# MoE expert loop: new order of the two expert pairs and the shared expert within a group, with new PSUM bank assignments and a new order of accumulating adds

A Trainium2 kernel in raw Bass, reviewed for correctness before it was run.

## The reference

~~~python
import numpy as np
import jax
import jax.numpy as jnp
def _softmax(x, axis=-1):
    return jax.nn.softmax(x, axis=axis)
def _gelu(x):
    return jax.nn.gelu(x, approximate=True)
def _silu(x):
    return jax.nn.silu(x)
def _sigmoid(x):
    return jax.nn.sigmoid(x)
def _layernorm(x, axis=-1, eps=1e-05):
    m = jnp.mean(x, axis=axis, keepdims=True)
    v = jnp.var(x, axis=axis, keepdims=True)
    return (x - m) / jnp.sqrt(v + eps)
def _scatter_add(tgt, idx, src, axis=0):
    return tgt.at[idx].add(src)
def _segment_sum(src, seg, n):
    return jax.ops.segment_sum(src, seg, n)
kernel_name = 'mk_seq_preln_d1_jaxref_r4_f49497'
def setup_inputs(seed: int=0):
    np.random.seed(seed)
    _w = jnp.asarray
    def _L0_attn_setup():
        import jax, jax.numpy as jnp
        import numpy as np
        D_MODEL = 512
        GN_EPS = 1e-05
        key = jax.random.key(seed)
        ks = jax.random.split(key, 6)
        B, T, D = (4, 512, D_MODEL)
        s = 1.0 / np.sqrt(D)
        return {'x': jax.random.normal(ks[0], (B, T, D), dtype=jnp.float32), 'Wr': jax.random.normal(ks[1], (D, D), dtype=jnp.float32) * s, 'Wk': jax.random.normal(ks[2], (D, D), dtype=jnp.float32) * s, 'Wv': jax.random.normal(ks[3], (D, D), dtype=jnp.float32) * s, 'Wo': jax.random.normal(ks[4], (D, D), dtype=jnp.float32) * s, 'decay': jnp.ones((D,), dtype=jnp.float32) * 0.99, 'gn_weight': jnp.ones((D,), dtype=jnp.float32), 'gn_bias': jnp.zeros((D,), dtype=jnp.float32)}
    _L0_attn_in = _L0_attn_setup()
    def _L0_ffn_setup():
        import jax, jax.numpy as jnp
        import numpy as np
        E = 64
        K = 4
        H = 512
        I = 384
        C = 64
        B, S = (1, 512)
        key = jax.random.key(seed)
        ks = jax.random.split(key, 8)
        sh = 1.0 / np.sqrt(H).astype(np.float32)
        si = 1.0 / np.sqrt(I).astype(np.float32)
        return {'x': jax.random.normal(ks[0], (B, S, H), jnp.float32), 'w_router': jax.random.normal(ks[1], (E, H), jnp.float32) * sh, 'w_gate': jax.random.normal(ks[2], (E, H, I), jnp.float32) * sh, 'w_up': jax.random.normal(ks[3], (E, H, I), jnp.float32) * sh, 'w_down': jax.random.normal(ks[4], (E, I, H), jnp.float32) * si, 'w_sh_gate': jax.random.normal(ks[5], (H, I), jnp.float32) * sh, 'w_sh_up': jax.random.normal(ks[6], (H, I), jnp.float32) * sh, 'w_sh_down': jax.random.normal(ks[7], (I, H), jnp.float32) * si}
    _L0_ffn_in = _L0_ffn_setup()
    _d = {'L0_attn_x': _L0_attn_in['x'], 'L0_attn_Wr': _L0_attn_in['Wr'], 'L0_attn_Wk': _L0_attn_in['Wk'], 'L0_attn_Wv': _L0_attn_in['Wv'], 'L0_attn_Wo': _L0_attn_in['Wo'], 'L0_attn_decay': _L0_attn_in['decay'], 'L0_attn_gn_weight': _L0_attn_in['gn_weight'], 'L0_attn_gn_bias': _L0_attn_in['gn_bias'], 'L0_ffn_w_router': _L0_ffn_in['w_router'], 'L0_ffn_w_gate': _L0_ffn_in['w_gate'], 'L0_ffn_w_up': _L0_ffn_in['w_up'], 'L0_ffn_w_down': _L0_ffn_in['w_down'], 'L0_ffn_w_sh_gate': _L0_ffn_in['w_sh_gate'], 'L0_ffn_w_sh_up': _L0_ffn_in['w_sh_up'], 'L0_ffn_w_sh_down': _L0_ffn_in['w_sh_down']}
    _x0 = _d['L0_attn_x']
    _d['L0_attn_x'] = jax.random.normal(jax.random.fold_in(jax.random.key(seed), 1), (2, 1024, 512), dtype=_x0.dtype)
    del _x0
    return _d
def reference(L0_attn_x, L0_attn_Wr, L0_attn_Wk, L0_attn_Wv, L0_attn_Wo, L0_attn_decay, L0_attn_gn_weight, L0_attn_gn_bias, L0_ffn_w_router, L0_ffn_w_gate, L0_ffn_w_up, L0_ffn_w_down, L0_ffn_w_sh_gate, L0_ffn_w_sh_up, L0_ffn_w_sh_down):
    def _L0_attn_ref(x, Wr, Wk, Wv, Wo, decay, gn_weight, gn_bias):
        import jax, jax.numpy as jnp
        import numpy as np
        D_MODEL = 512
        GN_EPS = 1e-05
        B, T, D = x.shape
        r = jax.nn.sigmoid(jnp.einsum('btd,ed->bte', x, Wr))
        k = jnp.einsum('btd,ed->bte', x, Wk)
        v = jnp.einsum('btd,ed->bte', x, Wv)
        d = jax.nn.sigmoid(decay)
        log_decay = jnp.log(jnp.clip(d, 1e-07, None))
        pos = jnp.arange(T, dtype=x.dtype)
        scale = jnp.exp(pos[:, None] * log_decay[None, :])
        scaled = k * v / jnp.clip(scale, 1e-10, None)[None]
        state = jnp.cumsum(scaled, axis=1) * scale[None]
        out = r * state
        mean = jnp.mean(out, axis=(1, 2), keepdims=True)
        var = jnp.mean(jnp.square(out - mean), axis=(1, 2), keepdims=True)
        normed = (out - mean) * jax.lax.rsqrt(var + GN_EPS)
        normed = normed * gn_weight + gn_bias
        return jnp.einsum('btd,ed->bte', normed, Wo)
    def _L0_ffn_ref(x, w_router, w_gate, w_up, w_down, w_sh_gate, w_sh_up, w_sh_down):
        import jax, jax.numpy as jnp
        import numpy as np
        E = 64
        K = 4
        H = 512
        I = 384
        C = 64
        B, S = (1, 512)
        b, s, h = x.shape
        xf = x.reshape(-1, h)
        T = xf.shape[0]
        P = T * K
        logits = xf @ w_router.T
        top_vals, top_idx = jax.lax.top_k(logits, K)
        w_tok = jax.nn.softmax(top_vals.astype(jnp.float32), axis=-1)
        e_flat = top_idx.reshape(-1)
        tok_flat = jnp.repeat(jnp.arange(T), K)
        w_flat = w_tok.reshape(-1)
        order = jnp.argsort(e_flat)
        tok_s = tok_flat[order]
        w_s = w_flat[order]
        counts = jnp.zeros((E,), jnp.int32).at[e_flat].add(1)
        offsets = jnp.cumsum(counts) - counts
        pos = offsets[:, None] + jnp.arange(C)[None, :]
        valid = jnp.arange(C)[None, :] < counts[:, None]
        pos_c = jnp.clip(pos, 0, P - 1)
        tok_ec = tok_s[pos_c]
        w_ec = jnp.where(valid, w_s[pos_c], 0.0)
        x_ec = xf[tok_ec]
        g = jax.nn.silu(jnp.einsum('ech,ehi->eci', x_ec, w_gate))
        u = jnp.einsum('ech,ehi->eci', x_ec, w_up)
        y = jnp.einsum('eci,eih->ech', g * u, w_down)
        contrib = (y * w_ec[..., None]).reshape(-1, h)
        combined = jnp.zeros_like(xf).at[tok_ec.reshape(-1)].add(contrib)
        sg = jax.nn.silu(xf @ w_sh_gate)
        su = xf @ w_sh_up
        combined = combined + sg * su @ w_sh_down
        return combined.reshape(b, s, h)
    x = L0_attn_x
    x = x + _L0_attn_ref(_layernorm(x, axis=-1), L0_attn_Wr, L0_attn_Wk, L0_attn_Wv, L0_attn_Wo, L0_attn_decay, L0_attn_gn_weight, L0_attn_gn_bias)
    x = x + _L0_ffn_ref(_layernorm(x, axis=-1), L0_ffn_w_router, L0_ffn_w_gate, L0_ffn_w_up, L0_ffn_w_down, L0_ffn_w_sh_gate, L0_ffn_w_sh_up, L0_ffn_w_sh_down)
    return x
_drawn_inputs = setup_inputs
def setup_inputs(seed=0):
    import zlib
    import numpy as np
    out = dict(_drawn_inputs(seed))
    spreads = {'L0_attn_decay': (0.9900000095367432, 0.2),
     'L0_attn_gn_weight': (1.0, 0.2),
     'L0_attn_gn_bias': (0.0, 0.1)}
    factors = {}
    for name, (base, spread) in spreads.items():
        noise = np.random.default_rng([zlib.crc32(name.encode()), seed]).standard_normal(out[name].shape)
        drawn = base * np.exp(spread * noise) if base else spread * noise
        out[name] = jnp.asarray(drawn.astype(out[name].dtype))
    for name, factor in factors.items():
        out[name] = (out[name] * factor).astype(out[name].dtype)
    return out
~~~

## The kernel before

This version passed the check below.

Parts that the change does not touch are left out, as marked.

~~~python
from contextlib import ExitStack
import concourse.bass as bass
from concourse import mybir
F32 = mybir.dt.float32
F32R = mybir.dt.float32r
U32 = mybir.dt.uint32
I32 = mybir.dt.int32
ALU = mybir.AluOpType
ACT = mybir.ActivationFunctionType
AX = mybir.AxisListType
P = 128
SEQS, T, D = 2, 1024, 512
TOKENS = SEQS * T
KC = D // P
TILES = T // P
HALF = 512
STEPS = KC * T // HALF
E, TOPK, I, C = 64, 4, 384, 64
IC = I // P
ROW = D + E
LN_EPS = 1e-5
SENTINEL, TAKEN = -3.0e38, -3.3e38
NORMS = 2 * TILES + 1
MEMBER = 4096.0
GROUPS = E // 4
W = KC * I
PIECES = 2
ADD = 16
ADDS = 5 * ADD
def moe_block(nc, x, wr, wk, wv, wo, decay, gn_w, gn_b, w_router, w_gate, w_up, w_down,
              sh_gate, sh_up, sh_down, out):
    xw_dram = nc.dram_tensor("xw_dram", [TOKENS, ROW], F32, kind="Internal").ap()
    xt_dram = nc.dram_tensor("xt_dram", [TOKENS // P, P, D], F32, kind="Internal").ap()
    with ExitStack() as ctx:
        def sem(name):
            return ctx.enter_context(nc.semaphore(name))
        def sem2(name):
            return [sem(f"{name}{u}") for u in range(2)]
        bank = [ctx.enter_context(nc.psum_tensor(f"bank{i}", [P, 512], F32)) for i in range(8)]
# ... lines 40 to 44 left out
        def room(size):
            at = top[0]
            top[0] += size
            return at
        def tile(name, shape, dt=F32, at=None):
            size = 4
            for n in shape[1:]:
# ... lines 52 to 69 left out
        RING = 4
# ... lines 71 to 137 left out
        ctx.enter_context(nc.sbuf_tensor("arena", [P, (arena_end - nc.sbuf_base + 3) // 4], F32))
# ... lines 139 to 146 left out
        def chunk(ap, c, n=KC):
            return ap.rearrange("p (m c) -> p c m", c=n)[:, c, :]
        def need(eng, s, v):
            if not isinstance(v, int) or v > 0:
                eng.wait_ge(s, v)
# ... lines 152 to 207 left out
        class Steps:
            def __init__(self, eng, s):
                self.eng, self.s, self.base, self.n = eng, s, 0, 0
            def then(self, ins, apart=False):
                self.n += 1
                ins.then_inc(self.s, 1)
                self.eng.wait_ge(self.s, self.base + self.n)
                if apart:
# ... lines 216 to 220 left out
        def _(sp):
# ... lines 222 to 228 left out
            def load_matrix(j, r, u, k):
                wait((g_ready, u_ready, d_ready)[k][1 - u], j - 1 + u)
                m = j * 6 + (u * 3 + k)
                for n in range(2 * PIECES):
# ... lines 233 to 240 left out
            def load_shared_tile(j):
                wait(u_ready[2], j)
                sp.dma_start(xS[:, :, :].rearrange("p c t -> p (c t)"),
                             xt_dram[bass.ds(j, 1)].rearrange("a p n -> (a p) n")).then_inc(xS_full, 16)
            for n in range(2):
                load_x(n, xin_place)
# ... lines 247 to 257 left out
            for n in range(6, TILES + 2):
                sp.wait_ge(xn_ready, n - 6 + 1 if n < TILES else n - TILES + 5)
                load_x(n, xin_place)
            sp.wait_ge(xn_ready, TILES)
# ... lines 262 to 302 left out
        def _(pool):
# ... lines 304 to 327 left out
            def scale_step(s):
# ... lines 329 to 332 left out
                if b == 0:
                    pool.wait_ge(inv_ready, s + 1)
                pool.tensor_tensor(v_sb[u][:, :], v_sb[u][:, :], inv[:, c, t], ALU.mult).then_inc(vscaled, 1)
                pool.wait_ge(sig_done, s + 1)
                pool.tensor_tensor(r_sb[u][:, :], r_sb[u][:, :], scale[:, c, t], ALU.mult).then_inc(rscaled, 1)
            def out_low(s):
                u, c, h = s % 2, s % KC, s % STEPS // KC
# ... lines 340 to 343 left out
            def add_row(n):
# ... lines 345 to 347 left out
                pool.wait_ge(full, value)
                pool.tensor_tensor(x2[n][:, :], x2[n][:, :], row[:, :], ALU.add).then_inc(xrow_done, 1)
            def store_weights(b):
                pool.wait_ge(wgt_ready, b + 1)
# ... lines 352 to 376 left out
                scale_step(s)
                if s > STEPS:
                    out_low(s - 1)
                if s == STEPS + 4:
                    store_weights(0)
            out_low(2 * STEPS - 1)
            powers(1)
            add_row(TILES)
            add_row(TILES + 1)
            for n in range(TILES, 2 * TILES):
                powers(1)
                if n + 2 < 2 * TILES:
                    add_row(n + 2)
            store_weights(1)
            def gather(j, u):
                need(pool, xg_turned[u], j)
                need(pool, wcol_ready[u], j)
                seq.then(pool.tensor_copy(gidx[u][:, :], pair_idx[:, bass.ds(j * 2 + u, 1)]), apart=True)
                pool.indirect_dma_start(out=xg[u][:, :], out_offset=None, in_=xw_dram[:, :],
                                        in_offset=bass.IndirectOffsetOnAxis(ap=gidx[u][:, :], axis=0),
                                        ).then_inc(xg_full[u], 16)
            def add_group(j):
                n = 0
                for u in range(2):
                    for e, (y, ready) in enumerate(((yA, yA_ready), (yB, yB_ready))):
                        pool.wait_ge(ready[u], j + 1)
                        seq.then(pool.tensor_copy(sidx[e][:, :], idx[0:C, bass.ds(j * 4 + u * 2 + e, 1)]), apart=True)
                        need(pool, added, j * ADDS + n * ADD)
                        pool.nop(nofuse=True)
                        pool.indirect_dma_start(out=out[:, :],
                                                out_offset=bass.IndirectOffsetOnAxis(ap=sidx[e][:, :], axis=0),
                                                in_=y[u][:, :], in_offset=None,
                                                compute_op=ALU.add).then_inc(added, ADD)
                        n += 1
                pool.wait_ge(yS_ready, j + 1)
                pool.wait_ge(added, j * ADDS + n * ADD)
                pool.dma_start(out[bass.ds(j * P, P), :], yS[:, :], accum_op=ALU.add).then_inc(added, ADD)
            for i in range(4):
                pool.wait_ge(x2_stored[i], 16 * SEQS * TILES // 4)
                pool.wait_ge(xw_stored[i], 16 * SEQS * TILES // 4)
            pool.wait_ge(wgt_stored, 16 * SEQS)
            pool.wait_ge(idx_ready, 3)
            for u in range(2):
                gather(0, u)
            for u in range(2):
                gather(1, u)
            add_group(0)
            before = seq.n
            with pool.Fori(1, GROUPS - 1) as j:
                seq.loop(j - 1, 6, before)
                for u in range(2):
                    gather(j + 1, u)
                add_group(j)
            seq.base, seq.n = 0, before + 6 * (GROUPS - 2)
            add_group(GROUPS - 1)
            pool.wait_ge(added, GROUPS * ADDS)
        @block.scalar
        def _(act):
            def turned_x(n):
                bank_n = n % 2 if n < TILES else 1
                act.wait_ge(xn_turned, n + 1)
                if n == TILES:
                    act.wait_ge(k_ready, STEPS)
                i = n % TILES
                act.activation(x_hi[:, :, i * P:(i + 1) * P], ps_t[bank_n][:, :].rearrange("p (c t) -> p c t", c=KC),
                               ACT.Copy).then_inc(xhi_ready, 1)
            def step(s):
                u = s % 2
                act.wait_ge(r_ready, s + 1)
                need(act, outlo_done, s - 1)
                need(act, stat_done, s - 1)
                if s == STEPS:
                    act.wait_ge(logit_ready, TILES)
# ... lines 450 to 452 left out
                act.wait_ge(v_ready, s + 1)
                need(act, kv_done, s - 1)
                if s == STEPS:
                    act.wait_ge(xw_turned, TILES)
                    for i in range(4):
                        act.wait_ge(xw_stored[i], 16 * TILES // 4)
                act.activation(v_sb[u][:, :], ps_v[u][:, :], ACT.Copy).then_inc(vcopy_done, 1)
            def out_high(s):
                u, c, h = s % 2, s % KC, s % STEPS // KC
# ... lines 462 to 464 left out
                if s == STEPS:
                    act.wait_ge(y_ready, TILES)
                act.activation(out_hi[:, c, h * HALF:(h + 1) * HALF], r_sb[u][:, :], ACT.Copy).then_inc(outhi_done, 1)
            def turned_xw(n):
                b = n // TILES
# ... lines 470 to 475 left out
                if n % TILES == 0:
                    act.wait_ge(outlo_done, (b + 1) * STEPS)
                last = n - (2 if n < TILES else 4)
                if 0 <= last and not TILES <= n < TILES + 4:
                    act.wait_ge(logit_ready, last + 1)
                    act.wait_ge(xwT_stored[last % 4], 16 * (last // 4 + 1))
                act.activation(xwT[n][:, :, :], ps_t[n % 2 if b else 0][:, :].rearrange("p (c t) -> p c t", c=KC),
                               ACT.Copy).then_inc(xwT_ready, 1)
                act.wait_ge(xwT_ready, n + 1)
                act.dma_start(xt_dram[n], xwT[n][:, :, :].rearrange("p c t -> p (c t)")).then_inc(xwT_stored[n % 4], 16)
# ... lines 486 to 494 left out
            for c in range(KC):
                act.activation(scale[:, c, :], pos_i[:, :], ACT.Exp, scale=dec[:, 3, c:c + 1]).then_inc(setup, 1)
            for n in range(4):
                turned_x(n)
                if n < 3:
                    act.wait_ge(raw_in[n], 16)
                    act.activation(w_hi[n][:, :, :], raw[n][:, :, :], ACT.Copy).then_inc(hi_ready, 1)
            for c in range(KC):
                act.wait_ge(power_ready, c + 1)
                act.activation(inv[:, c, :], inv[:, c, :], ACT.Exp).then_inc(inv_made, 1)
            act.wait_ge(rows_ready, 1)
            act.activation(row_w[:, :], ps_r[1][:, :], ACT.Copy).then_inc(rows_copied, 1)
            act.wait_ge(rows_ready, 2)
            act.activation(row_b[:, :], ps_v[1][:, :], ACT.Copy).then_inc(rows_copied, 1)
            act.wait_ge(vectors_in, 16 * 2)
            act.wait_ge(raw_in[3], 16)
            for c in range(KC):
                act.activation(wo_hi[:, c, :], raw[3][:, c, :], ACT.Copy, scale=gnw_sb[:, c:c + 1]).then_inc(wo_hi_ready, 1)
            for s in range(STEPS):
                step(s)
# ... lines 515 to 520 left out
            for i in range(TILES):
                if i + 1 < TILES:
                    turned_x(TILES + 1 + i)
                turned_xw(i)
            for s in range(STEPS, 2 * STEPS):
                step(s)
                if s > STEPS:
                    out_high(s - 1)
                if s == STEPS + 1:
                    exponentials(0)
            out_high(2 * STEPS - 1)
            for n in range(TILES, 2 * TILES):
                turned_xw(n)
            exponentials(1)
            def turned_tokens(j, u):
                act.wait_ge(xg_turned[u], j + 1)
                need(act, u_ready[u], j)
                act.activation(xT[u][:, :, :], ps_xt[:, :].rearrange("p (c t) -> p c t", c=KC),
                               ACT.Copy).then_inc(xT_ready[u], 1)
            def group(j, last=False):
                def silu(n, u):
                    act.wait_ge(g_ready[n], j + 1)
                    need(act, gu_ready[n], j)
                    act.activation(sg[n][:, :], ps_g[u][:, 0:I], ACT.Silu).then_inc(sg_ready[n], 1)
                silu(0, 0)
                silu(1, 1)
                silu(2, 0)
                for u in range(2):
                    act.wait_ge(d_ready[u], j + 1)
                    act.wait_ge(wcol_ready[u], j + 1)
                    need(act, added, (j - 1) * ADDS + (2 * u + 1) * ADD)
                    act.activation(yA[u][:, :], ps_d[u][0:C, :], ACT.Copy, scale=wcol[u][0:C, :]).then_inc(yA_ready[u], 1)
                if not last:
                    turned_tokens(j + 1, 0)
                act.wait_ge(d_ready[2], j + 1)
                need(act, added, (j - 1) * ADDS + ADDS)
                act.activation(yS[:, :], ps_d[0][:, :], ACT.Copy).then_inc(yS_ready, 1)
                if not last:
                    turned_tokens(j + 1, 1)
            for u in range(2):
                turned_tokens(0, u)
            group(0)
            with act.Fori(1, GROUPS - 1) as j:
                group(j)
            group(GROUPS - 1, last=True)
        @block.vector
        def _(dve):
            seq = Steps(dve, dve_seq)
            norms = [0, 0]
            def give_variance(var):
                dve.tensor_scalar(var_eps[norms[0] % 4][:, :], var, LN_EPS, None, ALU.add).then_inc(var_ready, 1)
                norms[0] += 1
            def take_power():
                norms[1] += 1
                dve.wait_ge(rstd_ready, norms[1])
                return rstd[(norms[1] - 1) % 4]
            def row_stats(src):
                u = norms[0] % 4
                seq.then(dve.bn_stats(stats[:, :], src[:, :]))
                seq.then(dve.bn_aggr(mv[u][:, :], stats[:, :]))
                give_variance(mv[u][:, 1:2])
            def normalise(src, dst):
                u = norms[1] % 4
                r = take_power()
                return dve.tensor_scalar(dst[:, :], src[:, :], mv[u][:, 0:1], r[:, :], ALU.subtract, ALU.mult)
            def x_stats(n):
                x_tile, full, value = xin_place(n)
                dve.wait_ge(full, value)
                row_stats(x_tile)
            def x_norm(n):
                need(dve, xn_turned, n - 1)
                normalise(xin_place(n)[0], xn[n % 2]).then_inc(xn_ready, 1)
            def x_low(n):
                bank_n = n % 2 if n < TILES else 1
                i = n % TILES
                dve.wait_ge(xhi_ready, n + 1)
                if n == TILES:
                    dve.wait_ge(k_ready, STEPS)
                for k in range(KC):
                    t = slice(i * P, (i + 1) * P)
                    ins = dve.tensor_tensor(x_lo[k][:, t], ps_t[bank_n][:, k * P:(k + 1) * P],
                                            x_hi[:, k, t].bitcast(F32), ALU.subtract)
                ins.then_inc(xlo_ready, 1)
            def invert(s):
                c, h = s % KC, s // KC
                t = slice(h * HALF, (h + 1) * HALF)
                dve.tensor_scalar(inv[:, c, t], inv[:, c, t], 1e10, None, ALU.min).then_inc(inv_ready, 1)
            def step(s):
                u, c, h = s % 2, s % KC, s % STEPS // KC
                dve.wait_ge(k_ready, s + 1)
                dve.wait_ge(vscaled, s + 1)
                dve.tensor_tensor(kv[:, :], ps_k[u][:, :], v_sb[u][:, :], ALU.mult).then_inc(kv_done, 1)
                dve.wait_ge(kv_done, s + 1)
                seq.then(dve.tensor_tensor_scan(state[u][:, :], ones[:, :].to_broadcast([P, HALF]), kv[:, :],
                                                0.0 if h == 0 else carry[:, c:c + 1], ALU.mult, ALU.add))
                if h == 0:
                    seq.then(dve.tensor_copy(carry[:, c:c + 1], state[u][:, HALF - 1:HALF]))
                dve.wait_ge(rscaled, s + 1)
                dve.tensor_tensor(r_sb[u][:, :], state[u][:, :], r_sb[u][:, :], ALU.mult).then_inc(out_done, 1)
                dve.wait_ge(out_done, s + 1)
                dve.bn_stats(gstats[:, s % STEPS, :], r_sb[u][:, :]).then_inc(stat_done, 1)
# ... lines 622 to 625 left out
            def partition_variance(b):
# ... lines 627 to 630 left out
                dve.scalar_tensor_tensor(out=gtmp[:, 2:3], in0=gtmp[:, 1:2], scalar=gtmp[:, 1:2], in1=gmv[:, 1:2],
                                         op0=ALU.mult, op1=ALU.add).then_inc(gpart_ready, 1)
            def sequence_variance(b):
                dve.wait_ge(gmean_ready, 2 * b + 2)
# ... lines 635 to 642 left out
            def residual(n):
                dve.wait_ge(y_ready, n + 1)
                dve.wait_ge(xrow_done, n + 1)
                dve.scalar_tensor_tensor(out=x2[n][:, :], in0=ps_y[n % 4][:, :], scalar=grstd[:, :], in1=x2[n][:, :],
                                         op0=ALU.mult, op1=ALU.add).then_inc(x2_done, 1)
                dve.wait_ge(x2_done, n + 1)
                row_stats(x2[n])
# ... lines 650 to 657 left out
            def route(b):
# ... lines 659 to 673 left out
                dve.wait_ge(dve_seq, seq.n)
                dve.tensor_scalar(mask[:, :, :], logits[:, :, 0:E], TAKEN, None, ALU.is_equal).then_inc(mask_ready, 1)
                seq.then(dve.memset(logits[:, :, E:], SENTINEL))
                yield
                for h in range(2):
                    dve.wait_ge(mask_turned, 2 * b + h + 1)
                    dve.scalar_tensor_tensor(out=key[:, h * HALF:(h + 1) * HALF], in0=ps_t[h][0:E, :], scalar=MEMBER,
                                             in1=ramp[:, h * HALF:(h + 1) * HALF],
                                             op0=ALU.mult, op1=ALU.add).then_inc(keys_made, 1)
                dve.wait_ge(exp_done, b + 1)
                dve.wait_ge(mask_ready, b + 1)
# ... lines 685 to 687 left out
                dve.tensor_tensor(wgt[:, :, :], wgt[:, :, :], wsum[:, :, :].to_broadcast([P, TILES, E]),
                                  ALU.mult).then_inc(wgt_ready, 1)
                yield
                dve.wait_ge(keys_made, 2 * b + 2)
# ... lines 692 to 699 left out
            for n in range(1, 6):
                x_stats(n)
                x_norm(n - 1)
                if n == 1:
                    dve.wait_ge(setup, 1)
                    dve.tensor_scalar(dec[:, 2, :], dec[:, 1, :], 1e-7, None, ALU.max).then_inc(setup, 1)
                if n == 2:
                    dve.wait_ge(setup, 3)
                    seq.then(dve.tensor_scalar(dec[:, 4, :], dec[:, 3, :], -1.0, None, ALU.mult))
                if n in (3, 4):
                    for c in (2 * n - 6, 2 * n - 5):
                        dve.tensor_scalar(inv[:, c, :], pos_i[:, :], dec[:, 4, c:c + 1], 30.0,
                                          ALU.mult, ALU.min).then_inc(power_ready, 1)
                if n >= 2:
                    x_low(n - 2)
# ... lines 715 to 718 left out
            for s in range(STEPS):
                if s + 1 < STEPS:
                    invert(s + 1)
                if s in (1, 2):
                    for c in (2 * s - 2, 2 * s - 1):
                        dve.wait_ge(wo_hi_ready, c + 1)
                        dve.scalar_tensor_tensor(out=wo_lo[:, c, :], in0=raw[3][:, c, :], scalar=gnw_sb[:, c:c + 1],
                                                 in1=wo_hi[:, c, :].bitcast(F32), op0=ALU.mult,
                                                 op1=ALU.subtract).then_inc(wo_lo_ready, 1)
                step(s)
# ... lines 729 to 754 left out
            for s in range(STEPS, 2 * STEPS):
                step(s)
                for _ in range(1 if s < STEPS + 3 else 2):
                    next(routing, None)
            for _ in routing:
                pass
# ... lines 761 to 772 left out
            for _ in route(1):
                pass
            seq.then(dve.tensor_scalar(cand[:, C:], cand[:, C:], -float(T), None, ALU.add))
            for k in range(C // 8):
                seq.then(dve.max(slots[:, 8 * k:8 * k + 8], cand[:, :]))
                if k < C // 8 - 1:
                    seq.then(dve.match_replace(cand[:, :], slots[:, 8 * k:8 * k + 8], cand[:, :], -1.0))
            seq.then(dve.tensor_scalar(bump[:, :], slots[:, :], MEMBER, MEMBER, ALU.is_ge, ALU.mult))
            seq.then(dve.tensor_tensor(slots[:, :], slots[:, :], bump[:, :], ALU.subtract))
            for h in range(2):
                dve.tensor_scalar(tok2[:, h, :], slots[:, :], -1.0, float(TOKENS), ALU.mult, ALU.add).then_inc(tok_ready, 1)
            dve.wait_ge(tok_turned, 1)
            dve.tensor_copy(idx[:, :], ps_g[0][:, 0:E]).then_inc(idx_ready, 1)
            dve.tensor_copy(pair_idx[0:C, :], chunk(ps_g[0][0:C, 0:E], 0, 2)).then_inc(idx_ready, 1)
            dve.tensor_copy(pair_idx[C:P, :], chunk(ps_g[0][C:P, 0:E], 1, 2)).then_inc(idx_ready, 1)
            def group(j):
                def gated(n, u):
                    dve.wait_ge(sg_ready[n], j + 1)
                    dve.wait_ge(u_ready[n], j + 1)
                    need(dve, gu_turned[n], j)
                    dve.tensor_tensor(gu[n][:, :], sg[n][:, :], ps_u[u][:, 0:I], ALU.mult).then_inc(gu_ready[n], 1)
                def turn_copy(n, src):
                    dve.wait_ge(gu_turned[n], j + 1)
                    need(dve, d_ready[n], j)
                    dve.tensor_copy(guT[n][:, :, :], src[:, 0:I].rearrange("p (c t) -> p c t", c=IC)).then_inc(guT_ready[n], 1)
                def y_odd(u):
                    dve.wait_ge(d_ready[u], j + 1)
                    dve.wait_ge(wcol_ready[u], j + 1)
                    need(dve, added, (j - 1) * ADDS + (2 * u + 2) * ADD)
                    dve.tensor_scalar(yB[u][:, :], ps_d[u][C:P, :], wcol[u][C:P, :], None, ALU.mult).then_inc(yB_ready[u], 1)
                for u in range(2):
                    dve.wait_ge(xg_full[u], 16 * (j + 1))
                    need(dve, yA_ready[u], j)
                    need(dve, yB_ready[u], j)
                    dve.tensor_copy(wcol[u][0:C, :], xg[u][0:C, bass.ds(j * 4 + (D + 2 * u), 1)])
                    dve.tensor_copy(wcol[u][C:P, :], xg[u][C:P, bass.ds(j * 4 + (D + 2 * u + 1), 1)]).then_inc(wcol_ready[u], 1)
                gated(0, 0)
                gated(1, 1)
                turn_copy(0, ps_ht)
                gated(2, 0)
                turn_copy(1, ps_ht)
                y_odd(0)
                turn_copy(2, ps_xt)
                y_odd(1)
            group(0)
            with dve.Fori(1, GROUPS) as j:
                group(j)
        @block.tensor
        def _(pe):
            def turn_x(n):
                pe.wait_ge(xn_ready, n + 1)
                need(pe, xlo_ready, n - 1 if n < TILES else n)
                bank_n = n % 2 if n < TILES else 1
                for c in range(KC):
                    ins = pe.transpose(ps_t[bank_n][:, c * P:(c + 1) * P], chunk(xn[n % 2][:, :], c), ident[:, :])
                ins.then_inc(xn_turned, 1)
            def output_rows():
                pe.wait_ge(vectors_in, 16 * 2)
                pe.wait_ge(raw_in[3], 16)
                for ps, vector in ((ps_r[1], gnw_sb), (ps_v[1], gnb_sb)):
                    for c in range(KC):
                        ins = pe.matmul(ps[:, :], vector[:, c:c + 1].to_broadcast([P, P]), raw[3][:, c, :],
                                        start=(c == 0), stop=(c == KC - 1))
                    ins.then_inc(rows_ready, 1)
            def step(s):
                u, c, h = s % 2, s % KC, s % STEPS // KC
                t = slice(h * HALF, (h + 1) * HALF)
# ... lines 840 to 844 left out
                if s % STEPS in (0, KC):
                    pe.wait_ge(xlo_ready, s // STEPS * TILES + (h + 1) * TILES // 2)
                for i, (ps, free, ready) in enumerate(((ps_r, sig_done, r_ready), (ps_v, vcopy_done, v_ready),
                                                       (ps_k, kv_done, k_ready))):
                    if s == 0:
                        pe.wait_ge(lo_ready, i + 1)
                    need(pe, free, s - 1)
                    parts = []
                    for k in range(KC):
                        hi, lo = chunk(w_hi[i][:, k, :], c), chunk(w_lo[i][:, k, :], c)
                        parts += [(hi, x_hi[:, k, t]), (hi, x_lo[k][:, t]), (lo, x_hi[:, k, t])]
                    for n, (w, xp) in enumerate(parts):
                        ins = pe.matmul(ps[u][:, :], w, xp, start=(n == 0), stop=(n == len(parts) - 1))
                    ins.then_inc(ready, 1)
            def average(b, n):
                pe.wait_ge(gpart_ready, 2 * b + n + 1)
                pe.matmul(ps_mean[:, n:n + 1], mean_mat[:, :], gmv[:, 0:1] if n == 0 else gtmp[:, 2:3],
                          start=True, stop=True).then_inc(gmean_ready, 1)
            def project(n):
                i, b = n % TILES, n // TILES
                if i in (0, 4):
                    pe.wait_ge(outlo_done, b * STEPS + (KC if i == 0 else STEPS))
                if i < 4:
                    pe.wait_ge((sig_done, vcopy_done)[i % 2], (b + 1) * STEPS - 1 + i // 2)
# ... lines 869 to 871 left out
                for c in range(KC):
                    hi, lo = out_hi[:, c, i * P:(i + 1) * P], out_lo[:, c, i * P:(i + 1) * P]
                    parts += [(hi, wo_hi[:, c, :]), (hi, wo_lo[:, c, :]), (lo, wo_hi[:, c, :])]
                for m, (o, w) in enumerate(parts):
                    ins = pe.matmul(ps_y[n % 4][:, :], o, w, start=(m == 0), stop=(m == len(parts) - 1))
                ins.then_inc(y_ready, 1)
            def turn_xw(n):
                b = n // TILES
                bank_n = n % 2 if b else 0
                pe.wait_ge(xw_ready, n + 1)
                if n == 0:
                    pe.wait_ge(xlo_ready, TILES - 1)
                elif b and n < TILES + 2:
                    pe.wait_ge(keys_made, 2)
                else:
                    pe.wait_ge(xwT_ready, n - 1 if b else n)
                for c in range(KC):
                    ins = pe.transpose(ps_t[bank_n][:, c * P:(c + 1) * P], chunk(xw[n][:, :], c), ident[:, :])
                ins.then_inc(xw_turned, 1)
            def router(n):
                pe.wait_ge(xwT_ready, n + 1)
                if n % TILES < 2:
                    pe.wait_ge(kv_done, (n // TILES + 1) * STEPS)
                else:
                    pe.wait_ge(logit_copied, n - 1)
                for c in range(KC):
                    ins = pe.matmul(ps_l[n % 2][:, 0:E], xwT[n][:, c, :], router_sb[:, c, :],
                                    start=(c == 0), stop=(c == KC - 1))
                ins.then_inc(logit_ready, 1)
            def turn_masks(b):
                pe.wait_ge(xlo_ready, 2 * TILES)
                pe.wait_ge(xwT_ready, (b + 1) * TILES)
                pe.wait_ge(mask_ready, b + 1)
                for h in range(2):
                    for i in range(TILES // 2):
                        ins = pe.transpose(ps_t[h][0:E, i * P:(i + 1) * P], mask[:, h * (TILES // 2) + i, :], ident[:, :])
                    ins.then_inc(mask_turned, 1)
            pe.wait_ge(ident_steps, 2)
            for n in range(4):
# ... lines 911 to 946 left out
                turn_xw(i)
                if i > TILES:
                    router(i - 1)
            router(2 * TILES - 1)
            turn_masks(1)
            pe.wait_ge(tok_ready, 2)
            pe.transpose(ps_g[0][:, 0:E], tok2[:, :, :].rearrange("e a s -> e (a s)"), ident[0:E, 0:E]).then_inc(tok_turned, 1)
            pe.wait_ge(idx_ready, 3)
            pe.wait_ge(sh_full, 16 * 3)
            def turn_tokens(j, u):
                pe.wait_ge(xg_full[u], 16 * (j + 1))
                if u == 0:
                    need(pe, guT_ready[2], j)
                else:
                    pe.wait_ge(xT_ready[0], j + 1)
                for c in range(KC):
                    ins = pe.transpose(ps_xt[:, c * P:(c + 1) * P], chunk(xg[u][:, 0:D], c), ident[:, :])
                ins.then_inc(xg_turned[u], 1)
            def group(j, r, last=False):
                def weights_in(j, u, k):
                    for n in range(2 * PIECES):
                        pe.wait_ge(w_full[n], j * 96 + 16 * (u * 3 + k + 1))
                def gate_and_up(u):
                    pe.wait_ge(xT_ready[u], j + 1)
                    for w, (ps, ready) in enumerate(((ps_g[u], g_ready[u]), (ps_u[u], u_ready[u]))):
                        weights_in(j, u, w)
                        need(pe, (sg_ready, gu_ready)[w][1 if u else 2], j)
                        for c in range(KC):
                            for e in range(2):
                                ins = pe.matmul(ps[e * C:(e + 1) * C, 0:I], xT[u][:, c, e * C:(e + 1) * C],
                                                gate_up(r, u, e, w)[:, c, :], start=(c == 0), stop=(c == KC - 1))
                        ins.then_inc(ready, 1)
                def shared_gate_and_up():
                    pe.wait_ge(xS_full, 16 * (j + 1))
                    for w, (ps, ready) in enumerate(((ps_g[0], g_ready[2]), (ps_u[0], u_ready[2]))):
                        pe.wait_ge((sg_ready, gu_ready)[w][0], j + 1)
                        for c in range(KC):
                            ins = pe.matmul(ps[:, 0:I], xS[:, c, :], sh_gu[w][:, c, :],
                                            start=(c == 0), stop=(c == KC - 1))
                        ins.then_inc(ready, 1)
                def turn_gated(n, dst):
                    pe.wait_ge(gu_ready[n], j + 1)
                    if n == 0:
                        need(pe, guT_ready[1], j)
                    elif n == 1:
                        pe.wait_ge(guT_ready[0], j + 1)
                    for c in range(IC):
                        ins = pe.transpose(dst[:, c * P:(c + 1) * P], chunk(gu[n][:, :], c, IC), ident[:, :])
                    ins.then_inc(gu_turned[n], 1)
                def down_pair(u):
                    pe.wait_ge(guT_ready[u], j + 1)
                    weights_in(j, u, 2)
                    if u == 0:
                        need(pe, yS_ready, j)
                    else:
                        need(pe, yA_ready[1], j)
                        need(pe, yB_ready[1], j)
                    for c in range(IC):
                        for e in range(2):
                            ins = pe.matmul(ps_d[u][e * C:(e + 1) * C, :], guT[u][:, c, e * C:(e + 1) * C],
                                            down(r, u, e)[:, c, :], start=(c == 0), stop=(c == IC - 1))
                    ins.then_inc(d_ready[u], 1)
                def down_shared():
                    pe.wait_ge(guT_ready[2], j + 1)
                    pe.wait_ge(yA_ready[0], j + 1)
                    pe.wait_ge(yB_ready[0], j + 1)
                    for c in range(IC):
                        ins = pe.matmul(ps_d[0][:, :], guT[2][:, c, :], sh_dn[:, c, :],
                                        start=(c == 0), stop=(c == IC - 1))
                    ins.then_inc(d_ready[2], 1)
                gate_and_up(0)
                gate_and_up(1)
                turn_gated(0, ps_ht)
                shared_gate_and_up()
                turn_gated(1, ps_ht)
                down_pair(0)
                turn_gated(2, ps_xt)
                down_pair(1)
                if not last:
                    turn_tokens(j + 1, 0)
                down_shared()
                if not last:
                    turn_tokens(j + 1, 1)
            for u in range(2):
                turn_tokens(0, u)
            group(0, 0)
            with pe.Fori(0, (GROUPS - 4) // 3) as i:
                for n in range(3):
                    group(i * 3 + (n + 1), (n + 1) % 3)
            for j in range(GROUPS - 3, GROUPS):
                group(j, j % 3, last=j == GROUPS - 1)
_ARGS = ["L0_attn_x", "L0_attn_Wr", "L0_attn_Wk", "L0_attn_Wv", "L0_attn_Wo", "L0_attn_decay", "L0_attn_gn_weight",
         "L0_attn_gn_bias", "L0_ffn_w_router", "L0_ffn_w_gate", "L0_ffn_w_up", "L0_ffn_w_down",
         "L0_ffn_w_sh_gate", "L0_ffn_w_sh_up", "L0_ffn_w_sh_down"]
_SWAPPED = {"L0_attn_Wr", "L0_attn_Wk", "L0_attn_Wv", "L0_attn_Wo", "L0_ffn_w_router"}
def kernel(**inputs):
    import numpy as _np
    import concourse.bacc as _bacc
    from concourse import mybir as _mybir
    from concourse.bass_utils import run_bass_kernel_spmd as _run
    nc = _bacc.Bacc("TRN2", target_bir_lowering=False, num_devices=1)
    arrays, args = {}, []
    for name in _ARGS:
        a = _np.asarray(inputs[name])
        if name in _SWAPPED:
            a = a.T
        if name == "L0_attn_x":
            a = a.reshape(-1, a.shape[-1])
        a = _np.ascontiguousarray(a)
        arrays[f"in_{name}"] = a
        args.append(nc.dram_tensor(f"in_{name}", a.shape, _mybir.dt.from_np(a.dtype), kind="ExternalInput").ap())
    shape = inputs["L0_attn_x"].shape
    out = nc.dram_tensor("out_dram", (shape[0] * shape[1], shape[2]), F32, kind="ExternalOutput").ap()
# ... lines 1060 to 1063 left out
~~~

## The change

The group body is reordered so that the shared expert's work sits between the first and the second expert pair instead of following both pairs' gate and up products. Both pairs now share the banks `ps_g[0]`, `ps_u[0]` and `ps_d[0]`, while the shared expert has `ps_g[1]`, `ps_u[1]` and `ps_d[1]` to itself. One unit's matmuls can then run while another's SiLU, gating and evacuation are under way, and weights are consumed in the order they are loaded. GpSimd adds `yS` between the two pairs, and the `added` thresholds on ScalarE and VectorE are renumbered to match.

~~~diff
--- before.py
+++ after.py
@@ -397,8 +397,13 @@
                                         ).then_inc(xg_full[u], 16)
             def add_group(j):
                 n = 0
                 for u in range(2):
+                    if u:
+                        pool.wait_ge(yS_ready, j + 1)
+                        pool.wait_ge(added, j * ADDS + n * ADD)
+                        pool.dma_start(out[bass.ds(j * P, P), :], yS[:, :], accum_op=ALU.add).then_inc(added, ADD)
+                        n += 1
                     for e, (y, ready) in enumerate(((yA, yA_ready), (yB, yB_ready))):
                         pool.wait_ge(ready[u], j + 1)
                         seq.then(pool.tensor_copy(sidx[e][:, :], idx[0:C, bass.ds(j * 4 + u * 2 + e, 1)]), apart=True)
                         need(pool, added, j * ADDS + n * ADD)
@@ -407,11 +412,8 @@
                                                 out_offset=bass.IndirectOffsetOnAxis(ap=sidx[e][:, :], axis=0),
                                                 in_=y[u][:, :], in_offset=None,
                                                 compute_op=ALU.add).then_inc(added, ADD)
                         n += 1
-                pool.wait_ge(yS_ready, j + 1)
-                pool.wait_ge(added, j * ADDS + n * ADD)
-                pool.dma_start(out[bass.ds(j * P, P), :], yS[:, :], accum_op=ALU.add).then_inc(added, ADD)
             for i in range(4):
                 pool.wait_ge(x2_stored[i], 16 * SEQS * TILES // 4)
                 pool.wait_ge(xw_stored[i], 16 * SEQS * TILES // 4)
             pool.wait_ge(wgt_stored, 16 * SEQS)
@@ -541,23 +543,25 @@
                 def silu(n, u):
                     act.wait_ge(g_ready[n], j + 1)
                     need(act, gu_ready[n], j)
                     act.activation(sg[n][:, :], ps_g[u][:, 0:I], ACT.Silu).then_inc(sg_ready[n], 1)
-                silu(0, 0)
-                silu(1, 1)
-                silu(2, 0)
-                for u in range(2):
+                def y_even(u):
                     act.wait_ge(d_ready[u], j + 1)
                     act.wait_ge(wcol_ready[u], j + 1)
-                    need(act, added, (j - 1) * ADDS + (2 * u + 1) * ADD)
-                    act.activation(yA[u][:, :], ps_d[u][0:C, :], ACT.Copy, scale=wcol[u][0:C, :]).then_inc(yA_ready[u], 1)
+                    need(act, added, (j - 1) * ADDS + (3 * u + 1) * ADD)
+                    act.activation(yA[u][:, :], ps_d[0][0:C, :], ACT.Copy, scale=wcol[u][0:C, :]).then_inc(yA_ready[u], 1)
+                silu(0, 0)
+                silu(2, 1)
+                y_even(0)
+                act.wait_ge(d_ready[2], j + 1)
+                need(act, added, (j - 1) * ADDS + 3 * ADD)
+                act.activation(yS[:, :], ps_d[1][:, :], ACT.Copy).then_inc(yS_ready, 1)
                 if not last:
                     turned_tokens(j + 1, 0)
-                act.wait_ge(d_ready[2], j + 1)
-                need(act, added, (j - 1) * ADDS + ADDS)
-                act.activation(yS[:, :], ps_d[0][:, :], ACT.Copy).then_inc(yS_ready, 1)
+                silu(1, 0)
                 if not last:
                     turned_tokens(j + 1, 1)
+                y_even(1)
             for u in range(2):
                 turned_tokens(0, u)
             group(0)
             with act.Fori(1, GROUPS - 1) as j:
@@ -797,23 +801,23 @@
                     dve.tensor_copy(guT[n][:, :, :], src[:, 0:I].rearrange("p (c t) -> p c t", c=IC)).then_inc(guT_ready[n], 1)
                 def y_odd(u):
                     dve.wait_ge(d_ready[u], j + 1)
                     dve.wait_ge(wcol_ready[u], j + 1)
-                    need(dve, added, (j - 1) * ADDS + (2 * u + 2) * ADD)
-                    dve.tensor_scalar(yB[u][:, :], ps_d[u][C:P, :], wcol[u][C:P, :], None, ALU.mult).then_inc(yB_ready[u], 1)
+                    need(dve, added, (j - 1) * ADDS + (3 * u + 2) * ADD)
+                    dve.tensor_scalar(yB[u][:, :], ps_d[0][C:P, :], wcol[u][C:P, :], None, ALU.mult).then_inc(yB_ready[u], 1)
                 for u in range(2):
                     dve.wait_ge(xg_full[u], 16 * (j + 1))
                     need(dve, yA_ready[u], j)
                     need(dve, yB_ready[u], j)
                     dve.tensor_copy(wcol[u][0:C, :], xg[u][0:C, bass.ds(j * 4 + (D + 2 * u), 1)])
                     dve.tensor_copy(wcol[u][C:P, :], xg[u][C:P, bass.ds(j * 4 + (D + 2 * u + 1), 1)]).then_inc(wcol_ready[u], 1)
                 gated(0, 0)
-                gated(1, 1)
+                gated(2, 1)
                 turn_copy(0, ps_ht)
-                gated(2, 0)
+                turn_copy(2, ps_xt)
+                y_odd(0)
+                gated(1, 0)
                 turn_copy(1, ps_ht)
-                y_odd(0)
-                turn_copy(2, ps_xt)
                 y_odd(1)
             group(0)
             with dve.Fori(1, GROUPS) as j:
                 group(j)
@@ -967,20 +971,20 @@
                     for n in range(2 * PIECES):
                         pe.wait_ge(w_full[n], j * 96 + 16 * (u * 3 + k + 1))
                 def gate_and_up(u):
                     pe.wait_ge(xT_ready[u], j + 1)
-                    for w, (ps, ready) in enumerate(((ps_g[u], g_ready[u]), (ps_u[u], u_ready[u]))):
+                    for w, (ps, ready) in enumerate(((ps_g[0], g_ready[u]), (ps_u[0], u_ready[u]))):
                         weights_in(j, u, w)
-                        need(pe, (sg_ready, gu_ready)[w][1 if u else 2], j)
+                        need(pe, (sg_ready, gu_ready)[w][1 - u], j + u)
                         for c in range(KC):
                             for e in range(2):
                                 ins = pe.matmul(ps[e * C:(e + 1) * C, 0:I], xT[u][:, c, e * C:(e + 1) * C],
                                                 gate_up(r, u, e, w)[:, c, :], start=(c == 0), stop=(c == KC - 1))
                         ins.then_inc(ready, 1)
                 def shared_gate_and_up():
                     pe.wait_ge(xS_full, 16 * (j + 1))
-                    for w, (ps, ready) in enumerate(((ps_g[0], g_ready[2]), (ps_u[0], u_ready[2]))):
-                        pe.wait_ge((sg_ready, gu_ready)[w][0], j + 1)
+                    for w, (ps, ready) in enumerate(((ps_g[1], g_ready[2]), (ps_u[1], u_ready[2]))):
+                        need(pe, (sg_ready, gu_ready)[w][2], j)
                         for c in range(KC):
                             ins = pe.matmul(ps[:, 0:I], xS[:, c, :], sh_gu[w][:, c, :],
                                             start=(c == 0), stop=(c == KC - 1))
                         ins.then_inc(ready, 1)
@@ -989,45 +993,43 @@
                     if n == 0:
                         need(pe, guT_ready[1], j)
                     elif n == 1:
                         pe.wait_ge(guT_ready[0], j + 1)
+                    else:
+                        pe.wait_ge(xT_ready[1], j + 1)
                     for c in range(IC):
                         ins = pe.transpose(dst[:, c * P:(c + 1) * P], chunk(gu[n][:, :], c, IC), ident[:, :])
                     ins.then_inc(gu_turned[n], 1)
                 def down_pair(u):
                     pe.wait_ge(guT_ready[u], j + 1)
                     weights_in(j, u, 2)
-                    if u == 0:
-                        need(pe, yS_ready, j)
-                    else:
-                        need(pe, yA_ready[1], j)
-                        need(pe, yB_ready[1], j)
+                    need(pe, yA_ready[1 - u], j + u)
+                    need(pe, yB_ready[1 - u], j + u)
                     for c in range(IC):
                         for e in range(2):
-                            ins = pe.matmul(ps_d[u][e * C:(e + 1) * C, :], guT[u][:, c, e * C:(e + 1) * C],
+                            ins = pe.matmul(ps_d[0][e * C:(e + 1) * C, :], guT[u][:, c, e * C:(e + 1) * C],
                                             down(r, u, e)[:, c, :], start=(c == 0), stop=(c == IC - 1))
                     ins.then_inc(d_ready[u], 1)
                 def down_shared():
                     pe.wait_ge(guT_ready[2], j + 1)
-                    pe.wait_ge(yA_ready[0], j + 1)
-                    pe.wait_ge(yB_ready[0], j + 1)
+                    need(pe, yS_ready, j)
                     for c in range(IC):
-                        ins = pe.matmul(ps_d[0][:, :], guT[2][:, c, :], sh_dn[:, c, :],
+                        ins = pe.matmul(ps_d[1][:, :], guT[2][:, c, :], sh_dn[:, c, :],
                                         start=(c == 0), stop=(c == IC - 1))
                     ins.then_inc(d_ready[2], 1)
                 gate_and_up(0)
-                gate_and_up(1)
+                shared_gate_and_up()
                 turn_gated(0, ps_ht)
-                shared_gate_and_up()
-                turn_gated(1, ps_ht)
+                turn_gated(2, ps_xt)
                 down_pair(0)
-                turn_gated(2, ps_xt)
-                down_pair(1)
+                down_shared()
                 if not last:
                     turn_tokens(j + 1, 0)
-                down_shared()
+                gate_and_up(1)
                 if not last:
                     turn_tokens(j + 1, 1)
+                turn_gated(1, ps_ht)
+                down_pair(1)
             for u in range(2):
                 turn_tokens(0, u)
             group(0, 0)
             with pe.Fori(0, (GROUPS - 4) // 3) as i:
~~~

## The check

The check is the build for the chip, then a run in the instruction-level simulator with its race detector on. The run must end, and the outputs must be finite and agree with the reference within bounds. The ways it can end:

A. it passes
B. a data race: two accesses to the same memory (SBUF, PSUM or DRAM) that nothing orders, a PSUM bank conflict among them
C. a semaphore race: a wait that different increments can meet, or an increment or clear that is not ordered with a wait and can change what the wait sees
D. deadlock or hang: instructions wait on each other for ever, whether the build finds the cycle, the simulator stops, or the run times out
E. NaN or inf turns up in an output or on the way
F. wrong values: finite, but they differ from the reference by more than the check allows
G. a read of memory that was never written or still holds another tile's data, or an access out of bounds
H. the build refuses the kernel: no space, an operand or instruction that the hardware rules do not allow, or a check of the builder such as low-precision accumulation
I. the chip stops the program with an error

## The review, before the run

**PSUM banks, in group j.**
- `ps_g[0]` is written by gate(j,0) and gate(j,1) and read by `silu(0, 0)` and `silu(1, 0)`. The wait `need(pe, (sg_ready, gu_ready)[w][1 - u], j + u)` gives `sg_ready[1] >= j` for u=0 and `sg_ready[0] >= j+1` for u=1. Each names the previous occupant.
- `ps_u[0]` follows the same pattern through `gu_ready`, with readers `gated(0, 0)` and `gated(1, 0)`.
- `ps_g[1]` and `ps_u[1]` hold only the shared expert. Their writes wait for `sg_ready[2]` and `gu_ready[2]` at j, and the readers are `silu(2, 1)` and `gated(2, 1)`.
- `ps_d[0]`: down_pair(0) waits for `yA_ready[1]` and `yB_ready[1]` at j. down_pair(1) waits for index 0 at j+1. Both halves' readers are covered. ScalarE and VectorE still read different partition halves, as before.
- `ps_d[1]`: `need(pe, yS_ready, j)` matches the only reader, the `yS` copy.
- `ps_ht` alternates between units 0 and 1. The waits are `guT_ready[1] >= j` and `guT_ready[0] >= j+1`.
- `ps_xt` is the bank most exposed by the move, because turn_gated(2) no longer follows gate_and_up(1). The new `else: pe.wait_ge(xT_ready[1], j + 1)` covers the copy of the preceding tokens. turn_tokens(j+1,0) then waits for `guT_ready[2] >= j+1`, and turn_tokens(j+1,1) waits for `xT_ready[0] >= j+2`.
- On the first trip the early write to `ps_g[1]` and `ps_u[1]` follows `pe.wait_ge(idx_ready, 3)`. That wait comes after VectorE's route(1), which waits for `exp_done`. The earlier readers of these banks have therefore finished.

**Adds.** The order per group is yA0, yB0, yS, yA1, yB1, each worth 16, so 80 in total.
- Buffers come free at +16, +32, +48, +64 and +80.
- The code waits for (3u+1)·16, giving 16 and 64 for `yA`; (3u+2)·16, giving 32 and 80 for `yB`; and 48 for `yS`. All five match.
- At j=0 every threshold is zero or negative and is skipped.
- The adds stay serial because n runs from 0 to 4. The next group's first add waits for (j+1)·80, and the end wait `GROUPS * ADDS` holds.
- `sidx[0]` is reused after n=0 is known done at n=1, and after n=3 is known done at n=4. `sidx[1]` from n=4 is covered by the next group's first add wait.
- The six sequence steps per trip in `seq.loop(j - 1, 6, before)` are unchanged.

**SBUF.** `sg`, `gu`, `guT`, `xT`, `wcol` and `xg` keep waits by unit index, which do not depend on the order. `turned_tokens(j + 1, 1)` still waits for `u_ready[1] >= j+1`, which gate_and_up(1) now gives before turn_tokens(j+1,1).

**Deadlock.**
- TensorE runs g0, S, turn0, turn2, d0, dS, tokens0, g1, tokens1, turn1, d1.
- ScalarE runs silu0, silu2, yA0, yS, tokens0, silu1, tokens1, yA1.
- VectorE runs gated0, gated2, copy0, copy2, yB0, gated1, copy1, yB1.
- Every wait points to an earlier step of the same group or to group j-1.
- tokens0 needs gather(j+1), which GpSimd issues after add_group(j-1) and before add_group(j). It needs group j's `wcol` and `xg_turned[u]` from turn_tokens(j,u), both earlier, so no cycle forms.

**SyncE, the place that deserves the least trust.** Its load order is partly hidden.
- A weight load waits on the event three halves earlier, and TensorE now visits halves in load order.
- `xS` for j must be issued before load (j+1,1,2), because that load waits for d(j,0), which followed S(j) in the old order too. Every weight load before that one waits on an event that still precedes S(j).
- In the other direction, S(j) now needs fewer loads than before.
- `w_full` counts `j * 96 + 16 * (u * 3 + k + 1)` are now taken in increasing order.

**Numerics and build.** Only the rounding order of the adds changes. Shapes, dtypes, operand partitions and instruction kinds are as before. Loop trips are unchanged: TensorE runs group 0, then 1–12, then 13–15, and the last group skips the token turns on both TensorE and ScalarE.

Chances: A 91%, B 3%, C 1%, D 3%, E 0.3%, F 0.7%, G 0.5%, H 0.4%, I 0.1%.
Forecast: A.

## The result

The version passed the check.

## Which parts matter

Each of these was run through the same check:

- the change without its part at lines 401 to 401 (from `for e, (y, ready) in enumerate(((yA, yA_ready), (yB, yB_ready))):`) of the kernel before: deadlocked ("DeadlockException: Deadlock detected! / simulate(): machine quiescent with 6 timeline(s) still parked — deadlock: /   core 0 I-1353: parked on SemWait { wait: SyncWait { sync_type: semaphore, id: 218, ant_name: Some("added"), wait_mode: sem_ge_reg, wait_value: None, wait_reg: Some("Pool_tmp_1350") }, receive_overhead_ns: 8 }")
- the change without its part at lines 411 to 560 (from `pool.wait_ge(yS_ready, j + 1)`) of the kernel before: deadlocked ("DeadlockException: Deadlock detected! / simulate(): machine quiescent with 8 timeline(s) still parked — deadlock: /   core 0 I-1261: parked on SemWait { wait: SyncWait { sync_type: semaphore, id: 213, ant_name: Some("yA_ready0"), wait_mode: sem_ge_imm, wait_value: Some(1), wait_reg: None }, receive_overhead_ns: 35 }")
- the change without its part at lines 801 to 815 (from `need(dve, added, (j - 1) * ADDS + (2 * u + 2) * ADD)`) of the kernel before: deadlocked ("DeadlockException: Deadlock detected! / simulate(): machine quiescent with 6 timeline(s) still parked — deadlock: /   core 0 I-1261: parked on SemWait { wait: SyncWait { sync_type: semaphore, id: 213, ant_name: Some("yA_ready0"), wait_mode: sem_ge_imm, wait_value: Some(1), wait_reg: None }, receive_overhead_ns: 35 }")

## Why

The change rests on three things: one unit order shared by three engines, five adds counted per group, and a wait for each PSUM bank's last reader. The runs decide the first two.

**Common unit order.** TensorE now runs `turn_gated(2, ps_xt)`, `down_pair(0)` and `down_shared()` before `gate_and_up(1)`. ScalarE and VectorE must therefore serve unit 2 before unit 1.

- *Run without lines 411 to 560.* ScalarE keeps its old order, `silu(1, 1)` before `silu(2, 0)`, while TensorE has `turn_gated(2, ps_xt)` before `gate_and_up(1)`. In group 0 ScalarE waits at `silu(1, 1)` for `g_ready[1]`, which TensorE raises only later. TensorE waits in `turn_gated(2, ps_xt)` for `gu_ready[2]`. VectorE owes that from `gated(2, 1)` and waits there for `sg_ready[2]`, which ScalarE raises only after `silu(1, 1)`. This run also leaves GpSimd's trailing `yS` add in place, which comes after the wait on `yA_ready[0]`.
- *Run without lines 801 to 815.* VectorE keeps `gated(1, 1)` before `gated(2, 0)`. ScalarE has `y_even(0)` before `silu(1, 0)`, and TensorE has `turn_gated(2, ps_xt)` before `down_pair(0)`. VectorE waits at `gated(1, 1)` for `sg_ready[1]`, ScalarE at `y_even(0)` for `d_ready[0]`, and TensorE for `gu_ready[2]` from VectorE.
- In both cycles `yA_ready[0]` never reaches 1. This agrees with the reported wait on `yA_ready0` with `wait_value: Some(1)`. The message does not name the waiting engine.

**Five adds per group.** `ADDS` is 5·16 = 80. The run without line 401 has no `yS` add, because the trailing one is removed as well. Group 0 then gives 64. In GpSimd's code group 0's adds come before the loop, and the loop's first add, at j=1, waits for `j * ADDS + n * ADD` = 80. The report shows a register-held wait on `added` (`Pool_tmp_1350`).

**Reuse of the add sources.** Each add waits for all earlier ones, so only one is in flight and each multiple of 16 in `added` names one add. The order yA0, yB0, yS, yA1, yB1 frees the buffers at 16, 32, 48, 64 and 80. The code uses `(3 * u + 1) * ADD`, `(3 * u + 2) * ADD` and `3 * ADD`. If the old `(2 * u + 2)` stayed for `yB[1]`, VectorE would wait for 64, when the last add is not yet known to be done, and could overwrite `yB[1]` while its add still reads it (not run alone).

**Shared banks.** `ps_g[0]`, `ps_u[0]` and `ps_d[0]` alternate between units 0 and 1. The index `[1 - u]` with count `j + u` names the other unit's reader each time. The former `need(pe, yS_ready, j)` in `down_pair(0)` would name a reader of what is now another bank.

For `ps_xt`, `pe.wait_ge(xT_ready[1], j + 1)` replaces the order that `gate_and_up(1)` used to give. Another chain also exists: `gu_ready[2]` needs `silu(2, 1)`, which ScalarE issues after that token copy; this chain rests on ScalarE finishing its instructions in order. Similar chains back several of the other bank waits.

**Not settled.** No run removes one bank wait or one threshold alone, so it is open which waits are needed and which repeat another order. SyncE's load order is partly left out, and for the hidden part only the pass vouches. No run shows a gain in speed.

## On a chip

The DMA skill page warns that when two transfers in flight share one semaphore, a threshold can be met before the earlier transfer has fully landed. TensorE waits on `w_full[n]` at successive multiples of 16, and the lines that would show how many loads share it at once are partly left out, so the printed code leaves this point open; the kernel already carried it before the change. That ScalarE and VectorE read `ps_d[0]` in its two partition halves agrees with the PSUM page's rule of bank and quadrant.

## The review in hindsight

The forecast was right. Two steps decided it: listing the new order of all three engines side by side, and matching 16, 32, 48, 64 and 80 to the five adds. The three runs with a part left out failed on exactly these two points, order and count.

Two steps were thinner than they read. "Every wait points to an earlier step of the same group or to group j-1" was stated without walking the waits that cross engines, such as `y_even(0)` on `d_ready[0]` against `turn_gated(2, ps_xt)` on `gu_ready[2]`. The conclusion holds, but waits of this kind are what close the cycles in the two runs with an old order.

The review also called `ps_xt` "the bank most exposed by the move" and credited only the new `xT_ready[1]` wait. The printed code has a second chain, through `gu_ready[2]`, `sg_ready[2]` and ScalarE's own order, which the review does not mention; no run shows whether the new wait is needed.

The least trust went to SyncE. Its argument, that the old order had already forced the place of the `xS` load, fits the pass, though the lines that would confirm it are left out.

## What to carry to other kernels

When work units are reordered in a kernel synchronised by hand, write each engine's new sequence side by side and walk the waits that cross engines. Two of the runs above deadlocked because one engine kept the old order.
When an add on a shared count is moved, recount the increments per trip and every threshold derived from them: one add fewer left 64 against a wait for 80.
When units come to share a PSUM bank, check that the waits cover every new reader of the bank: an early write can replace data not yet read, and a bank collision on the chip raises an error and can give wrong data, as the PSUM page states.
